# A change to a kernel

A Trainium2 kernel in raw Bass. Each change is traced through the code before it is run; then its result is given, and at the end why.

## The kernel

This version passes the check below. Parts that the changes do not touch are left out, as marked.

~~~python
import itertools
from contextlib import ExitStack, contextmanager
import concourse.bass as bass
from concourse import mybir
F32 = mybir.dt.float32
BF16 = mybir.dt.bfloat16
I32 = mybir.dt.int32
U32 = mybir.dt.uint32
U8 = mybir.dt.uint8
ALU = mybir.AluOpType
ACT = mybir.ActivationFunctionType
AX = mybir.AxisListType
P = 128
B, S, D = 32, 32, 512
# ... lines 15 to 22 left out
BANK = 512
# ... lines 24 to 49 left out
    def add(self, k=1):
# ... lines 51 to 55 left out
def rounds(eng, n, per):
    starts = [c.n for c, _ in per]
# ... lines 58 to 76 left out
class Attention:
    def __init__(self, name, dh, loads, cross=False, gated=False, rope=False):
# ... lines 79 to 81 left out
        self.halves = self.width // BANK
# ... lines 83 to 93 left out
def build(nc, t):
    with ExitStack() as ctx:
# ... lines 96 to 108 left out
        ident = sb("ident", P)
        psum = ctx.enter_context(nc.psum_tensor("psum", [P, 8 * BANK], F32))[:, :]
        bank = [psum[:, n * BANK:(n + 1) * BANK] for n in range(8)]
        PROJ, SCORE, TP = 0, 2, 6
# ... lines 113 to 177 left out
        logit1, prob1, ranked1, chosen1, place1 = (some(EXPERTS1) for _ in range(5))
        selb1, cumb1 = (some(EXPERTS1).bitcast(BF16)[:, 0:EXPERTS1] for _ in range(2))
# ... lines 180 to 188 left out
        y_d = nc.dram_tensor("expert_results", (BLOCKS1 * P, D), F32, kind="Internal").ap()
        plast_d = nc.dram_tensor("last_key_probs", (B, H * S), F32, kind="Internal").ap()
        noted_d = nc.dram_tensor("noted_slots", (CAP * EXPERTS, 3), F32, kind="Internal").ap()
        vrw_d = nc.dram_tensor("rest_rows", (B, D), F32, kind="Internal").ap()
        s_x0, s_x = sem("x_tile0_loaded"), sem("x_loaded")
        s_ident, s_const = sem("identity_loaded"), sem("constants_loaded")
        s_w = {n: sem("loaded_" + n) for n in ("q0", "k0", "v0", "o0", "bias_qk0", "bias_vo0", "qkv0", "gate0", "out0", "tables0", "iota128",
                                         "k1", "v1", "q1", "o1", "ctx_last", "bias_q1", "bias1", "bo1", "rope", "alibi", "aq1", "ak1", "av1", "ao1",
                                         "tables1", "experts1")}
        s_ctxh, s_tail_used = sem("ctx_head_loaded"), sem("ctx_tail_summed")
        s_tail = [sem("ctx_tail_even_loaded"), sem("ctx_tail_odd_loaded")]
        s_vrw_d, s_vrw = sem("rest_rows_written"), sem("rest_rows_loaded")
        s_ready = sem("small_tables_ready")
        s_xn = sem("xn_ready")
        s_proj, s_proj_free = sem("projection_full"), sem("projection_taken")
        s_tp, s_tp_free = sem("transposed_full"), sem("transposed_taken")
        s_s, s_sm, s_p = sem("scores_full"), sem("scores_masked"), sem("probs_ready")
        s_gate = sem("gate_ready")
        s_e, s_pt = sem("exponentials_ready"), sem("probs_turned")
        s_o, s_o_ready = sem("output_full"), sem("output_ready")
        s_end = {n: sem("finished_" + n) for n in ("xattn0", "attn0", "moe0", "xattn1", "attn1")}
        s_out = sem("stored")
        s_xn_d, s_x_d, s_x_back = sem("xn_rows_written"), sem("x_rows_written"), [sem("x_tile0_back"), sem("x_back")]
        s_logit, s_exp, s_sel = sem("logits_ready"), sem("routing_exp_ready"), sem("choice_ready")
        s_ew = [sem(f"expert_weights_{j}") for j in range(SLOTS)]
        s_onehot, s_idx, s_slot = sem("onehot_ready"), sem("slots_full"), sem("slots_ready")
        s_gather = [sem("gathered_even"), sem("gathered_odd")]
        s_xgt, s_xgt_free = sem("slots_turned"), sem("slots_turned_taken")
        s_g, s_gu, s_gtanh, s_h = sem("gate_full"), sem("up_full"), sem("expert_tanh_ready"), sem("hidden_ready")
        s_y, s_y_ready = sem("down_full"), sem("down_ready")
        s_scatter = sem("scattered")
        s_onehotT, s_late = sem("late_onehot_ready"), sem("late_rows_full")
        s_ctxT = [sem("ctx_columns_even"), sem("ctx_columns_odd")]
        s_ctxr = [sem("ctx_rows_even"), sem("ctx_rows_odd")]
        s_held = sem("held")
        s_unfilled, s_notes, s_noted_d, s_noted = sem("slots_unfilled"), sem("notes_ready"), sem("notes_written"), sem("notes_loaded")
        s_pcol, s_plast_d, s_plast = sem("last_key_ready"), sem("last_key_probs_written"), [sem("last_key_probs_even"), sem("last_key_probs_odd")]
        s_wmat, s_final = sem("expert_shares_ready"), sem("tile_final")
        s_xr = sem("routed_rows_normalised")
        s_xn2, s_sel1, s_place1 = sem("rows_normalised"), sem("choice1_ready"), sem("places_ready")
        s_zeros, s_cleared, s_scat1 = sem("zeros_ready"), sem("expert_rows_cleared"), sem("expert_rows_scattered")
        s_table, s_whole, s_yplace = sem("block_table_ready"), sem("last_tile_final"), sem("result_places_ready")
        s_xg1 = [sem(f"block_rows_{j}") for j in range(AHEAD)]
        s_y1 = [sem(f"block_results_stored_{j}") for j in range(3)]
        s_bias, s_bias_taken = sem("bias_full"), sem("bias_taken")
        s_yg = [sem(f"results_gathered_{j}") for j in range(SPARSE)]
        xattn0 = Attention("xattn0", DH, {"q": "q0", "k": "k0", "v": "v0", "out": "o0"}, cross=True)
        attn0 = Attention("attn0", DH, {"q": "qkv0", "gate": "gate0", "out": "out0"}, gated=True)
        attn1 = Attention("attn1", D // H, {"q": "aq1", "k": "ak1", "v": "av1", "out": "ao1"}, rope=True)
        weights = {(attn1, "q"): awq1, (attn1, "k"): awk1, (attn1, "v"): awv1, (attn1, "out"): awo1, (xattn0, "q"): wq0, (xattn0, "k"): wk0, (xattn0, "v"): wv0,
                   (xattn0, "out"): wo0, (attn0, "gate"): wgate0, (attn0, "out"): wout0}
        for n, which in enumerate("qkv"):
            weights[attn0, which] = wqkv0[:, n * W:(n + 1) * W]
        block = ctx.enter_context(nc.Block())
        CROSS_PROJ = 3 + H // 2
        CROSS_TILE = CROSS_PROJ + SEQS * KD + 3
        CROSS_TP = 2 * SEQS + 2 + H // 2
        def pe_project(pe, c, emit, banks=2):
            wait(pe, s_proj_free, c.proj.value(banks - 1))
            emit(bank[PROJ + c.proj.n % banks]).then_inc(s_proj, 1)
            c.proj.add()
        def pe_project_act(pe, c, emit):
            wait(pe, s_tp_free, c.tp.value(1))
            emit(bank[TP + c.tp.n % 2]).then_inc(s_tp, 1)
            c.tp.add()
        def pe_transpose(pe, c, pieces):
            wait(pe, s_tp_free, c.tp.value(1))
            to = bank[TP + c.tp.n % 2]
            for j, src in enumerate(pieces):
                done = nc.tensor.transpose(to[:, j * P:(j + 1) * P], src, ident[:, :])
            done.then_inc(s_tp, 1)
            c.tp.add()
        def pe_turn_xn(pe, c, parts, banks=2):
            c.xn.add()
            wait(pe, s_xn, c.xn.value())
            n = KD // parts
            for part in range(parts):
                def emit(to):
                    for j in range(n):
                        at = (part * n + j) * P
# ... lines 269 to 274 stand in the diff
            for part in range(2):
                pe_transpose(pe, c, [rows[:, (part * 2 + j) * P:(part * 2 + j + 1) * P] for j in range(2)])
            return c.tp.value()
        def router_logits(pe, c, turned):
            wait(pe, s_tp_free, turned)
            def emit(to):
                for j in range(KD):
                    done = nc.tensor.matmul(to[:, 0:EXPERTS], xrT[:, j * P:(j + 1) * P],
                                            router0[:, j * EXPERTS:(j + 1) * EXPERTS], start=(j == 0), stop=(j == KD - 1))
                return done
            pe_project(pe, c, emit)
        def slot_positions(pe, c):
            c.sel.add()
            wait(pe, s_sel, c.sel.value())
            def emit(to):
                nc.tensor.matmul(to[:, 0:EXPERTS], tri, selb, start=True, stop=False)
                return nc.tensor.matmul(to[:, 0:EXPERTS], ones, cumb, start=False, stop=True)
            pe_project(pe, c, emit)
        def turn_rows(pe, c, i):
            c.xn2.add()
            wait(pe, s_xn2, c.xn2.value())
            for part in range(2):
                pe_transpose(pe, c, [xn2[:, i * D + (part * 2 + j) * P:i * D + (part * 2 + j + 1) * P] for j in range(2)])
            return c.tp.value()
        def choice_logits(pe, c, turned):
            wait(pe, s_tp_free, turned)
            def emit(to):
                for j in range(KD):
                    done = nc.tensor.matmul(to[:, 0:EXPERTS1], xn2T[:, j * P:(j + 1) * P],
                                            router1[:, j * EXPERTS1:(j + 1) * EXPERTS1], start=(j == 0), stop=(j == KD - 1))
                return done
            pe_project(pe, c, emit)
        def positions_in_experts(pe, c):
            c.sel1.add()
            wait(pe, s_sel1, c.sel1.value())
            def emit(to):
                nc.tensor.matmul(to[:, 0:EXPERTS1], tri1, selb1, start=True, stop=False)
                return nc.tensor.matmul(to[:, 0:EXPERTS1], ones1, cumb1, start=False, stop=True)
            pe_project(pe, c, emit)
        def attention_pe(pe, st, c, following=None, entered=False):
            def turn_xn():
                c.xn.add()
                wait(pe, s_xn, c.xn.value())
                n = KD // st.parts
                for part in range(st.parts):
                    pe_transpose(pe, c, [xn[:, (part * n + j) * P:(part * n + j + 1) * P] for j in range(n)])
            def project(which, first=False, st=st):
                if first and which in st.loads:
                    pe.wait_ge(s_w[st.loads[which]], 16)
                src = ctxh if st.cross and which in "kv" else xnT
                if st.cross and which == "k":
                    c.ctxh.add(16)
                    wait(pe, s_ctxh, c.ctxh.value())
                w = weights[st, which].rearrange("p (k n) -> p k n", k=KD)
                for half_ in range(st.halves):
                    def turned(to):
                        for n in range(4):
                            at = half_ * BANK + n * P
                            for j in range(KD):
                                done = nc.tensor.matmul(to[:, n * P:(n + 1) * P], w[:, j, at:at + P],
                                                        src[:, j * P:(j + 1) * P], start=(j == 0), stop=(j == KD - 1))
                        return done
                    def plain(to):
                        for j in range(KD):
                            done = nc.tensor.matmul(to, src[:, j * P:(j + 1) * P], w[:, j, half_ * BANK:(half_ + 1) * BANK],
                                                    start=(j == 0), stop=(j == KD - 1))
                        return done
                    emit = turned if which in st.turned else plain
                    (pe_project_act if which in st.by_act else pe_project)(pe, c, emit)
            def queries_keys(first=False, st=st):
                wait(pe, s_tp_free, c.tp.value())
                project("q", first, st)
                project("k", first, st)
            def turn_rotated(src, taken):
                wait(pe, s_proj_free, taken)
                pe_transpose(pe, c, [src[:, j * P:(j + 1) * P] for j in range(4)])
                return pe, s_tp_free, c.tp.value()
            def rest_keys(taken):
                turn_rotated(q, taken)
                return turn_rotated(k, taken)
            def scores(turned):
# ... lines 356 to 358 left out
                for ch in range(st.chunks):
                    for r in range(st.rows):
                        rows = slice(r * st.dh, (r + 1) * st.dh)
                        for b in range(SEQS):
                            own = slice(ch * P + b * S, ch * P + (b + 1) * S)
                            done = nc.tensor.matmul(bank[SCORE + r][b * S:(b + 1) * S, ch * S:(ch + 1) * S],
# ... lines 365 to 374 left out
            def values():
# ... lines 376 to 378 left out
                for ch in range(st.chunks):
                    for b in range(SEQS):
                        own = slice(b * S, (b + 1) * S)
                        for r in range(st.rows):
                            h, n = ch * st.rows + r, r * st.chunks + ch
                            done = nc.tensor.matmul(bank[SCORE + b][r * st.dh:(r + 1) * st.dh, ch * S:(ch + 1) * S],
# ... lines 385 to 399 left out
                    pe_project(pe, c, emit)
            def rest_values():
                pe.wait_ge(s_tail_used, B)
                w = wv0.rearrange("p (k n) -> p k n", k=KD)
                def emit(to):
                    for j in range(KD):
                        for g in range(4):
                            done = nc.tensor.matmul(to[g * B:(g + 1) * B, 0:HD // 4], csum[:, j * B:(j + 1) * B],
                                                    w[:, j, g * HD // 4:(g + 1) * HD // 4], start=(j == 0), stop=(j == KD - 1))
                    return done
                pe_project(pe, c, emit)
            def turn_rest():
                wait(pe, s_proj_free, c.proj.value(2))
                def emit(to):
                    for j in range(2):
                        done = nc.tensor.transpose(to[:, j * P:(j + 1) * P], vrest[:, j * P:(j + 1) * P], ident)
                    return done
                pe_project(pe, c, emit)
            def rest_out():
                wait(pe, s_proj_free, c.proj.value())
                w = wo0.rearrange("p (k n) -> p k n", k=HD // P)
                def emit(to):
                    for j in range(HD // P):
                        for g in range(4):
                            at = (j % 2) * P + j // 2 * B
                            done = nc.tensor.matmul(to[g * B:(g + 1) * B, 0:P], vrestT[:, at:at + B],
                                                    w[:, j, g * P:(g + 1) * P], start=(j == 0), stop=(j == HD // P - 1))
                    return done
                pe_project(pe, c, emit)
            def tile(rest=False, turn=True, route=None):
                queries_keys()
                values()
                if rest:
                    rest_values()
                turned = second(rows=None if route is None else turn_routed(pe, c))
                if rest:
                    turn_rest()
                scores(turned)
                if rest:
                    rest_out()
                if turn:
                    turn_xn()
                project_out()
                if route is not None:
                    slot_positions(pe, c)
            def rotary():
                turn_xn()
                queries_keys(True)
                taken = c.proj.value()
                project("v", True)
                turned = rest_keys(taken)
                turn_xn()
                scores(turned)
                pe.wait_ge(s_w[st.loads["out"]], 16)
                for i in range(TILES - 2):
                    queries_keys()
                    taken_q, taken_k = c.proj.value(1), c.proj.value()
                    values()
                    project("v")
                    turn_rotated(q, taken_q)
                    project_out(range(0, 1))
                    turned = turn_rotated(k, taken_k)
                    turn_xn()
                    if i == 1:
                        pe.wait_ge(s_w["tables1"], 16 * TABLES1)
                    if i >= 1:
                        rows = turn_rows(pe, c, i - 1)
                    project_out(range(1, 2))
                    if i >= 2:
                        positions_in_experts(pe, c)
                    scores(turned)
                    if i >= 1:
                        choice_logits(pe, c, rows)
                queries_keys()
                taken = c.proj.value()
                values()
                project("v")
                turned = rest_keys(taken)
                positions_in_experts(pe, c)
                rows = turn_rows(pe, c, TILES - 3)
# ... lines 480 to 491 stand in the diff
                return rotary()
            if not entered:
                turn_xn()
                queries_keys(True)
            turned = second(True)
            scores(turned)
            turn_xn()
            pe.wait_ge(s_w[st.loads["out"]], 16)
            counts = [(c.xn, 1), (c.proj, st.per_proj), (c.tp, st.per_tp), (c.pt, 1), (c.o, 1)]
            if st.cross:
                counts += [(c.ctxh, 16)]
            if st.gated:
                tile()
                pe.wait_ge(s_w["tables0"], 16 * TABLES0)
                with rounds(pe, TILES - 3, counts + [(c.xr, 1), (c.sel, 1)]):
                    tile(route=0)
                tile(turn=False, route=0)
                values()
                project_out()
                return
            with rounds(pe, TILES - 3, counts):
                tile()
            tile(rest=True)
            tile()
            queries_keys(True, following)
            values()
            project_out()
# ... lines 519 to 528 stand in the diff
                wait(pe, s_slot, ROUND * r + e)
                info = slotinfo.rearrange("p (t e n) -> p t e n", t=SOUGHT, e=EXPERTS)
                for j in range(SOUGHT):
                    at = ROUND * r + e
                    if isinstance(at, int):
                        rhs = info[:, j, at, :]
                    else:
                        rhs = slotinfo[:, bass.ds(at * INFO + j * EXPERTS * INFO, INFO)]
                    done = nc.tensor.matmul(bank[7][:, 0:INFO], onehot[e % 2][:, j * CAP:(j + 1) * CAP], rhs,
                                            start=(j == 0), stop=(j == SOUGHT - 1))
                done.then_inc(s_idx, 1)
            def turn(e, r):
                wait(pe, s_gather[e % 2], 64 * r + 16 * (e // 2) + 16)
                wait(pe, s_xgt_free, ROUND * r + e)
                for j in range(KD):
                    done = nc.tensor.transpose(bank[4][:, j * P:(j + 1) * P], xg[e % 2][:, j * P:(j + 1) * P], ident)
                done.then_inc(s_xgt, 1)
            def gate_up(e, r):
                wait(pe, s_ew[e % SLOTS], 32 * r + 16 * (e // SLOTS) + 16)
                wait(pe, s_xgt_free, ROUND * r + e + 1)
                for m in range(2):
                    w = slots[e % SLOTS][:, m * KD * INTER:(m + 1) * KD * INTER]
                    to = bank[e % 2 * 2 + m]
                    for n in range(INTER // P):
                        for j in range(KD):
                            at = j * INTER + n * P
                            done = nc.tensor.matmul(to[:, n * P:(n + 1) * P], w[:, at:at + P],
                                                    xgT[e % 2][:, j * P:(j + 1) * P], start=(j == 0), stop=(j == KD - 1))
                    done.then_inc([s_g, s_gu][m], 1)
            def down(e, r):
                wait(pe, s_h, ROUND * r + e + 1)
                w = slots[e % SLOTS][:, 2 * KD * INTER:]
                for j in range(INTER // P):
# ... lines 562 to 570 stand in the diff
            def eight(r, final):
                for e in range(ROUND):
                    if not (final and e >= ROUND - 1):
                        gate_up(e + 1, r)
                    if not (final and e >= ROUND - 2):
                        turn(e + 2, r)
                    if not (final and e >= ROUND - 4):
                        slots_of(e + 4, r)
                    down(e, r)
            with pe.Fori(0, EXPERTS // ROUND - 1) as r:
                eight(r, False)
            eight(EXPERTS // ROUND - 1, True)
            pe.wait_ge(s_onehotT, LATE)
            for n in range(LATE):
                pe.wait_ge(s_y_ready, EXPERTS - LATE + n + 1)
                done = nc.tensor.matmul(bank[4], onehotT[n], y[n], start=(n == 0), stop=(n == LATE - 1))
            done.then_inc(s_late, 1)
        def cross_pe(pe, c):
            qpv = qp.rearrange("p (c b n) -> p c b n", c=KD, b=SEQS)
            utv = ut.rearrange("p (c h n) -> p c h n", c=KD, h=H)
            def project_q(behind):
                wait(pe, s_proj_free, c.proj.value(behind))
                w = wq1.rearrange("p (k n) -> p k n", k=KD)
                for half_ in range(2):
                    def emit(to):
                        for j in range(KD):
                            done = nc.tensor.matmul(to, xnT[:, j * P:(j + 1) * P], w[:, j, half_ * BANK:(half_ + 1) * BANK],
                                                    start=(j == 0), stop=(j == KD - 1))
                        return done
                    pe_project(pe, c, emit)
            def turn_q(behind=0):
                for half_ in range(2):
                    wait(pe, s_proj_free, c.proj.value(behind + 1 - half_))
                    pe_transpose(pe, c, [q1[:, (half_ * 4 + j) * P:(half_ * 4 + j + 1) * P] for j in range(4)])
            def queries_wk():
                turned = c.tp.value(1), c.tp.value()
                for pair in range(H // 2):
                    if pair % 4 == 0:
                        wait(pe, s_tp_free, turned[pair // 4])
                    wait(pe, s_proj_free, c.proj.value(1))
                    wait(pe, s_tp_free, c.tp.value(1))
                    for j in range(KD):
                        at = pair * D + j * P
                        for off, to in ((0, bank[PROJ + c.proj.n % 2]), (DH, bank[TP + c.tp.n % 2])):
                            done = nc.tensor.matmul(to[:, j * P:(j + 1) * P], wk1[off:off + DH, at:at + P],
                                                    qT1[off:off + DH, pair * P:(pair + 1) * P], start=True, stop=True)
                            if j == KD - 1:
                                done.then_inc(s_tp if off else s_proj, 1)
                    c.proj.add()
                    c.tp.add()
            def scores(b, rows=range(4), early=False):
                if rows[0] == 0:
                    c.ctxT[b % 2].add(16)
                    wait(pe, s_ctxT[b % 2], c.ctxT[b % 2].value())
                for rt in rows:
                    if early:
                        wait(pe, s_e, c.e.value(3 - rt))
                    for j in range(KD):
                        done = nc.tensor.matmul(bank[SCORE + rt][:, 0:NCTX], qpv[:, j, b, rt * P:(rt + 1) * P],
                                                ctxT[b % 2][:, j * NCTX:(j + 1) * NCTX], start=(j == 0), stop=(j == KD - 1))
                    done.then_inc(s_s, 1)
            def turn_weights(meanwhile):
                c.p.add(4)
                wait(pe, s_p, c.p.value())
                for kc in range(2):
                    pe_transpose(pe, c, [p1[:, rt * NCTX + kc * P:rt * NCTX + (kc + 1) * P] for rt in range(4)])
                    if kc == 0:
                        meanwhile()
            def mix(b, turned):
                c.ctxr[b % 2].add(16)
                wait(pe, s_ctxr[b % 2], c.ctxr[b % 2].value())
                wait(pe, s_tp_free, turned)
                for j in range(KD):
                    def emit(to):
                        for kc in range(2):
                            at = kc * D + j * P
                            done = nc.tensor.matmul(to, ctxr[b % 2][:, at:at + P], pT1[:, kc * 4 * P:(kc + 1) * 4 * P],
                                                    start=(kc == 0), stop=(kc == 1))
                        return done
                    pe_project(pe, c, emit)
            def mix_last(turned, between):
                b = SEQS - 1
                c.ctxr[b % 2].add(16)
                wait(pe, s_ctxr[b % 2], c.ctxr[b % 2].value())
                def product(to, j, kc):
                    at = kc * D + j * P
                    return nc.tensor.matmul(to, ctxr[b % 2][:, at:at + P], pT1[:, kc * 4 * P:(kc + 1) * 4 * P],
                                            start=(kc == 0), stop=(kc == 1))
                wait(pe, s_tp_free, turned[0])
                pair = [bank[PROJ + (c.proj.n + j) % 2] for j in range(2)]
                for j in range(2):
                    wait(pe, s_proj_free, c.proj.value(1 - j))
                    product(pair[j], j, 0)
                wait(pe, s_tp_free, turned[1])
                for j in range(2):
                    product(pair[j], j, 1).then_inc(s_proj, 1)
                    c.proj.add()
                for j in range(2, KD):
                    if j == KD - 1:
                        between()
                    def emit(to):
                        product(to, j, 0)
                        return product(to, j, 1)
                    pe_project(pe, c, emit)
            def out_heads(half_):
                w = wv1.rearrange("p (k n) -> p k n", k=KD)
                def emit(to):
                    for pair in range(half_ * 4, half_ * 4 + 4):
                        for j in range(KD):
                            for r in range(2):
                                h = pair * 2 + r
                                done = nc.tensor.matmul(to[r * DH:(r + 1) * DH, pair % 4 * P:(pair % 4 + 1) * P],
                                                        w[:, j, h * DH:(h + 1) * DH], utv[:, j, h, :],
                                                        start=(j == 0), stop=(j == KD - 1))
                    return done
                pe_project(pe, c, emit)
            def project_out():
                w = wo1.rearrange("p (k n) -> p k n", k=HD // P)
                halves = c.proj.value(1), c.proj.value()
                def emit(to):
                    for j in range(HD // P):
                        if j % 4 == 0:
                            wait(pe, s_proj_free, halves[j // 4])
                        done = nc.tensor.matmul(to, oT1[:, j * P:(j + 1) * P], w[:, j, :],
                                                start=(j == 0), stop=(j == HD // P - 1))
                    return done
                pe_project(pe, c, emit)
            def tile(final):
                for b in range(SEQS - 1):
                    c.e.add(4)
                    if b == 0:
                        scores(1, range(0, 2), True)
                        turn_weights(lambda: scores(1, range(2, 3)))
                    else:
                        turn_weights(lambda: scores(b + 1, range(0, 1)))
                    turned = c.tp.value()
                    scores(b + 1, range(3 if b == 0 else 1, 4))
                    mix(b, turned)
                c.e.add(4)
                turn_weights(lambda: None if final else pe_turn_xn(pe, c, 1))
                mix_last((c.tp.value(1), c.tp.value()), lambda: None if final else project_q(KD - 1))
                mixed = c.proj.value()
                if not final:
                    turn_q(1)
                    queries_wk()
                wait(pe, s_proj_free, mixed)
                out_heads(0)
                if not final:
                    wait(pe, s_proj_free, c.proj.value(1))
                    wait(pe, s_tp_free, c.tp.value())
                    scores(0)
                out_heads(1)
                project_out()
# ... lines 724 to 729 stand in the diff
            queries_wk()
            wait(pe, s_proj_free, c.proj.value())
            wait(pe, s_tp_free, c.tp.value())
            scores(0)
            pe.wait_ge(s_w["o1"], 16)
            with rounds(pe, TILES - 1, [(c.xn, 1), (c.proj, CROSS_TILE), (c.tp, CROSS_TP), (c.p, 4 * SEQS), (c.e, 4 * SEQS),
                                        *[(n, 16 * SEQS // 2) for n in c.ctxT + c.ctxr]]):
                tile(False)
            tile(True)
        def moe1_pe(pe, c, turned):
            def count_chosen(to):
                return nc.tensor.matmul(to[:, 0:EXPERTS1], ones1, cumb1, start=True, stop=True)
            def whole(e):
                def emit(to):
                    for j in range(KD):
                        done = nc.tensor.matmul(to, xn2T[:, j * P:(j + 1) * P], wexp1[:, e * W1 + j * D:e * W1 + (j + 1) * D],
                                                start=(j == 0), stop=(j == KD - 1))
                    return done
                pe_project(pe, c, emit)
            def turn_block(k):
                pe.wait_ge(s_xg1[k % AHEAD], 16 * (k // AHEAD + 1))
                pe_transpose(pe, c, [xgk[k % AHEAD][:, j * P:(j + 1) * P] for j in range(KD)])
                return c.tp.value()
            def one_block(k, turned):
                wait(pe, s_tp_free, turned)
                def emit(to):
                    for j in range(KD):
                        done = nc.tensor.matmul(to, xgkT[k % 2][:, j * P:(j + 1) * P], wexp1[:, bass.ds(where[k] + j * D, D)],
                                                start=(j == 0), stop=(j == KD - 1))
                    return done
                pe_project(pe, c, emit)
            def biases(group):
                pe.wait_ge(s_bias_taken, 4 * group)
                for r in range(4):
                    own = slice(r * S, (r + 1) * S)
                    nc.tensor.matmul(bank[SCORE + r], wT[own, group * P:(group + 1) * P], bexp[own, :],
                                     start=True, stop=True).then_inc(s_bias, 1)
            c.sel1.add()
            wait(pe, s_sel1, c.sel1.value())
            pe_project(pe, c, count_chosen)
            choice_logits(pe, c, turned)
            pe.wait_ge(s_w["experts1"], 16 * EXPERTS1)
            for e in range(FIRST1):
                whole(e)
            pe.wait_ge(s_table, 1)
            registers = [pe.alloc_register(f"block_expert_{k}") for k in range(BLOCKS1)]
            pe.load(registers, wfrom[0:1, :])
            where = [pe.snap(r, min_val=0, max_val=(EXPERTS1 - 1) * W1) for r in registers]
            turned = turn_block(0)
            for k in range(BLOCKS1):
                if k + 1 < BLOCKS1:
                    following = turn_block(k + 1)
                one_block(k, turned)
                turned = following
                if k == 0:
                    pe.wait_ge(s_wmat, 1)
                    pe_transpose(pe, c, [wmat[:, j * P:(j + 1) * P] for j in range(2)])
                    shares = c.tp.value()
                if k in (2, 5):
                    wait(pe, s_tp_free, shares)
                    biases(k // 3)
            for e in range(FIRST1, EXPERTS1):
                whole(e)
        def inverse_root(dve, var, root, step):
            nc.vector.tensor_scalar(root.bitcast(I32), var.bitcast(I32), -0.5, SEED, ALU.mult, ALU.add)
            for share in SHARES:
                dve.drain()
                nc.vector.scalar_tensor_tensor(step, root, var, root, ALU.mult, ALU.mult)
                dve.drain()
                nc.vector.scalar_tensor_tensor(root, step, 3.0 * share * share, root, ALU.subtract, ALU.mult)
            dve.drain()
        def layernorm(dve, i, to=xn, ready=s_xn, written=lambda: None):
            xt = x[:, bass.ds(i * D, D)]
            dve.drain()
            nc.vector.bn_stats(stats, xt)
            dve.drain()
            nc.vector.bn_aggr(mv, stats)
            dve.drain()
            nc.vector.tensor_scalar(var, mv[:, 1:2], EPS, None, ALU.add)
            dve.drain()
# ... lines 810 to 827 left out
        def dve_take(dve, c, op, banks=2):
            c.proj.add()
            wait(dve, s_proj, c.proj.value())
            op(bank[PROJ + (c.proj.n - 1) % banks]).then_inc(s_proj_free, 1)
# ... lines 832 to 937 left out
        def attention_dve(dve, st, c):
            def take(which, then=lambda: None):
                for half_ in range(st.halves):
                    part = slice(half_ * BANK, (half_ + 1) * BANK)
# ... lines 942 to 987 left out
            def shift_scores(i=None):
# ... lines 989 to 994 left out
                src = psum[:, SCORE * BANK:(SCORE + st.rows) * BANK].rearrange("p (r n) -> p r n", r=st.rows)[:, :, 0:st.chunks * S]
# ... lines 996 to 1025 left out
            def take_out():
                c.o.add(st.rows)
                wait(dve, s_o, c.o.value())
                src = psum[:, SCORE * BANK:(SCORE + SEQS) * BANK].rearrange("p (b n) -> p b n", b=SEQS)[:, :, 0:st.chunks * S]
# ... lines 1030 to 1183 left out
        def experts_dve(dve, c):
# ... lines 1185 to 1195 left out
            def answer(e, r, late=False):
# ... lines 1197 to 1199 left out
                src = bank[7]
# ... lines 1201 to 1219 left out
            def silu_up(e, r):
                wait(dve, s_gtanh, ROUND * r + e + 1)
                nc.vector.scalar_tensor_tensor(gtanh, gtanh, 1.0, bank[e % 2 * 2][:, 0:INTER], ALU.add, ALU.mult)
                dve.drain()
                wait(dve, s_gu, ROUND * r + e + 1)
                nc.vector.scalar_tensor_tensor(hid[e % 2], gtanh, 0.5, bank[e % 2 * 2 + 1][:, 0:INTER],
                                               ALU.mult, ALU.mult).then_inc(s_h, 1)
            def take_down(e, r):
                wait(dve, s_scatter, 128 * r + 16 * (e - 2) + 16)
                wait(dve, s_y, ROUND * r + e + 1)
                nc.vector.tensor_scalar(y[e % 2], bank[5 + e % 2], wslot[:, e % ROUND:e % ROUND + 1], None,
# ... lines 1231 to 1250 left out
        def cross_dve(dve, c):
            qpv = qp.rearrange("p (c b h n) -> p c b h n", c=KD, b=SEQS, h=H)
            utv = ut.rearrange("p (c h b n) -> p c h b n", c=KD, h=H, b=SEQS)
            def take_q():
                for half_ in range(2):
                    part = slice(half_ * BANK, (half_ + 1) * BANK)
# ... lines 1257 to 1271 left out
            def maxima(b):
                for rt in range(4):
                    c.s.add()
                    wait(dve, s_s, c.s.value())
                    nc.vector.tensor_reduce(negmax[:, rt:rt + 1], bank[SCORE + rt][:, 0:NCTX], AX.X, ALU.max, negate=True)
# ... lines 1277 to 1317 left out
            def take_heads(half_):
                part = slice(half_ * BANK, (half_ + 1) * BANK)
# ... lines 1320 to 1354 left out
            nc.vector.tensor_tensor(x[:, 0:D], x[:, 0:D], bank[4], ALU.add)
# ... lines 1356 to 1376 left out
        def moe1_dve(dve, c):
# ... lines 1378 to 1440 left out
            def take_biases(group):
                for r in range(4):
                    dve.wait_ge(s_bias, 4 * group + r + 1)
                    to = row(4 * group + r)
                    nc.vector.tensor_tensor(to, to, bank[SCORE + r], ALU.add).then_inc(s_bias_taken, 1)
# ... lines 1446 to 1474 left out
        def act_take(act, c, to, tanh=False, scale=None):
            c.tp.add()
            wait(act, s_tp, c.tp.value())
            src = bank[TP + (c.tp.n - 1) % 2][:, 0:to.free_size()]
# ... lines 1479 to 1495 left out
        def attention_act(act, st, c, entered=False):
# ... lines 1497 to 1500 left out
            def take_first():
                if st.gated:
                    for to, scale in ((qT, st.dh ** -0.5), (kT, None)):
                        for half_ in range(st.halves):
                            act_take(act, c, to[:, half_ * BANK:(half_ + 1) * BANK], scale=scale)
            def take_second():
                if st.gated:
                    wait(act, s_o_ready, c.o.value())
                    for half_ in range(st.halves):
                        act_take(act, c, gT[:, half_ * BANK:(half_ + 1) * BANK], tanh=True)
# ... lines 1511 to 1526 left out
            def rotary():
                own = [a.rearrange("p b (k n) -> p b k n", n=S) for a in (
                    psum[:, SCORE * BANK:(SCORE + SEQS) * BANK].rearrange("p (b n) -> p b n", b=SEQS)[:, :, 0:st.chunks * S],)][0]
# ... lines 1530 to 1592 left out
        def experts_act(act, c):
            def turned(e, r):
                wait(act, s_xgt, ROUND * r + e + 1)
                nc.scalar.copy(xgT[e % 2], bank[4]).then_inc(s_xgt_free, 1)
            def tanh(e, r):
                wait(act, s_h, ROUND * r + e)
                wait(act, s_g, ROUND * r + e + 1)
                nc.scalar.activation(gtanh, bank[e % 2 * 2][:, 0:INTER], ACT.Tanh, scale=0.5).then_inc(s_gtanh, 1)
# ... lines 1601 to 1612 left out
        def cross_act(act, c):
            qpv = qp.rearrange("p (c b h n) -> p c b h n", c=KD, b=SEQS, h=H)
            def turned(to):
                for half_ in range(2):
                    act_take(act, c, to[:, half_ * BANK:(half_ + 1) * BANK])
            def take_queries():
                for h in range(1, H, 2):
                    c.tp.add()
                    wait(act, s_tp, c.tp.value())
                    src = bank[TP + (c.tp.n - 1) % 2]
                    nc.scalar.copy(qpv[:, :, :, h, :], src.rearrange("p (c b n) -> p c b n", c=KD, b=SEQS)).then_inc(s_tp_free, 1)
            def exps():
                c.sm.add()
                wait(act, s_sm, c.sm.value())
                for rt in range(4):
                    nc.scalar.activation(p1[:, rt * NCTX:(rt + 1) * NCTX], bank[SCORE + rt][:, 0:NCTX], ACT.Exp,
# ... lines 1629 to 1670 left out
        def _(pe):
# ... lines 1672 to 1681 left out
        def _(dve):
# ... lines 1683 to 1693 left out
        def _(act):
# ... lines 1695 to 1703 left out
        def _(pool):
# ... lines 1705 to 1770 left out
        def _(sp):
# ... lines 1772 to 1781 left out
            sp.dma_start(ident, t["ident"]).then_inc(s_ident, 16)
# ... lines 1783 to 1935 left out
def kernel(**inputs):
# ... lines 1937 to 1948 left out
    arrays = {
# ... lines 1950 to 1958 left out
        "ident": np.eye(P, dtype=np.float32), "mask_causal": mask_causal,
# ... lines 1960 to 2007 left out
~~~

## The check

Each version is built for the chip and then run in the instruction-level simulator with its race detector on. The run must end, and the outputs must be finite and agree with the reference within bounds. A version can fail by a data race, a semaphore race, a deadlock, NaN or inf, wrong values, a read of memory that it has not written, or a refusal by the build. The simulator fills memory that was never written with NaN and refuses most reads of bytes that still belong to an earlier tile.

## Change 1, to the kernel above

~~~diff
--- before.py
+++ after.py
@@ -269,6 +269,9 @@
                         done = nc.tensor.transpose(to[:, j * P:(j + 1) * P], xn[:, at:at + P], ident[:, :])
                     return done
                 pe_project(pe, c, emit, banks)
+        def stay_busy(n):
+            for _ in range(n):
+                nc.tensor.matmul(bank[PROJ][:, BANK - P:], ident, ident, start=True, stop=True)
         def turn_routed(pe, c, rows=xr):
             c.xr.add()
             wait(pe, s_xr, c.xr.value())
@@ -480,12 +483,16 @@
                 scores(turned)
                 project_out()
                 choice_logits(pe, c, rows)
+                stay_busy(10)
                 values()
+                stay_busy(2)
                 project_out()
                 rows = turn_rows(pe, c, TILES - 2)
                 positions_in_experts(pe, c)
                 choice_logits(pe, c, rows)
+                stay_busy(9)
                 rows = turn_rows(pe, c, TILES - 1)
+                stay_busy(9)
                 positions_in_experts(pe, c)
                 return rows
             if st.rope:
@@ -519,10 +526,14 @@
         def route_pe(pe, c):
             turned = turn_routed(pe, c)
             router_logits(pe, c, turned)
+            stay_busy(7)
             turned = turn_routed(pe, c, xr_last)
+            stay_busy(4)
             slot_positions(pe, c)
             router_logits(pe, c, turned)
+            stay_busy(14)
             slot_positions(pe, c)
+            stay_busy(11)
         def experts_pe(pe, c):
             def slots_of(e, r):
                 wait(pe, s_onehot, ROUND * r + e + 1)
@@ -562,9 +573,13 @@
                     done = nc.tensor.matmul(bank[5 + e % 2], hid[e % 2][:, j * P:(j + 1) * P], w[:, j * D:(j + 1) * D],
                                             start=(j == 0), stop=(j == INTER // P - 1))
                 done.then_inc(s_y, 1)
-            for e in range(3):
+            slots_of(0, 0)
+            for e in range(1, 3):
+                stay_busy(4)
                 slots_of(e, 0)
+            stay_busy(6)
             turn(0, 0)
+            stay_busy(4)
             gate_up(0, 0)
             slots_of(3, 0)
             turn(1, 0)
@@ -724,6 +739,7 @@
             c.e.add(TILES * (2 + 1))
             for name in ("q1", "k1", "v1"):
                 pe.wait_ge(s_w[name], 16)
+            stay_busy(16)
             pe_turn_xn(pe, c, 1)
             project_q(0)
             turn_q()
~~~

### Trace

1. Hunks in order.
 - Hunk 1 adds `stay_busy(n)`: n matmuls of `ident` by `ident` into `bank[PROJ][:, BANK - P:]`. PROJ is 0, so this is bank 0, columns 384 to 511, all 128 partitions, `start=True`. It has no wait and no increment.
 - Hunk 2, the end of `rotary`: 10 after the first `choice_logits`, 2 after `values()`, and 9 and 9 around the last `turn_rows`.
 - Hunk 3, `route_pe`: 7, 4, 14 and 11 around the routing products.
 - Hunk 4, the start of `experts_pe`: `slots_of(0, 0)` is peeled from the loop, with 4 and 4 before the next two, then 6 and 4 around `turn(0, 0)`.
 - Hunk 5, `cross_pe`: 16 before `pe_turn_xn(pe, c, 1)`.

2. Operands. `ident` has 128 partitions and 128 columns, and `transpose(..., ident[:, :])` already reads it on PE. Output and operand shapes are 128 by 128, within one bank, and TensorE may write there. Every new call follows attention phases that have already transposed with `ident`. The `s_ident` wait itself is in omitted lines, but those earlier reads need it too. No NaN source appears, because the product is the identity matrix and the load precedes it.

3. Accumulation bits. The Trainium skill's PSUM page says `start` (first_mm) clears the bits of the whole 2 KiB bank in the quadrants written. Is any bank 0 group open at a call? `choice_logits`, `router_logits` and `slot_positions` all end with `stop` before returning, and so does each `slots_of` in bank 7. No group is split by a call, so no sum is lost.

4. Peeling of `slots_of`. Before: e = 0, 1, 2. After: e = 0, then 1, 2. The calls and the waits `wait(pe, s_onehot, ROUND * r + e + 1)` stay the same. No deadlock arises, since `stay_busy` waits on nothing and no counter changes.

5. Hunk 5, bank 0 before the cross phase. Its last expert user is `gate_up(62)` into `bank[0]`. `silu_up(62)` reads it and then increments `s_h` to 63, and ACT's `tanh(62)` comes before that through `s_gtanh`. PE's `down(63)` waits for `s_h` at 64. All bank 0 reads are therefore complete. The DVE's later `bank[4]` read is in another bank, so the 16 matmuls are ordered.

6. Hunk 4, start of the experts. Is bank 0 still being read? The last projections are those of `route_pe`. `pe_project` waits `c.proj.value(banks - 1)`, so with two banks it proves only that all but the newest projection were taken before the current one is issued. After the final `slot_positions`, the last two projections may both be unread, one of them in bank 0. The `s_onehot` wait of `slots_of(0, 0)` probably lies after the DVE has taken the positions; the producer is omitted. The calls in `experts_pe` may be ordered by it.

7. Hunk 3, `route_pe`. Give `router_logits` index n. Its wait is `s_proj_free >= n-1` in its own counting, so projection n-1 may also be untaken. Then `stay_busy(7)` issues with no wait. One of n-1 and n is in bank 0.
 - If n is in bank 0, DVE reads `to[:, 0:EXPERTS]` there through `dve_take` once `s_proj` arrives, while PE writes columns 384 to 511 of the same bank and the same partitions.
 - If n-1 is in bank 0, it is the last attention `project_out`. Its width is in the omitted lines 385 to 399. If it fills 512 columns, the bytes themselves overlap.

8. The pair `slot_positions` then `router_logits`, followed by `stay_busy(14)`, does not depend on any omitted width. Positions have index k and logits k+1. The logits' wait asks for projection k-1 to be taken and no more. One of the two is in bank 0 whatever the parity. Does any line make PE wait for the DVE to take it before the 14 matmuls? The next `s_proj_free` wait is in the following `slot_positions`, after them. Nothing printed orders the two.

9. Are the bytes disjoint there? Routing outputs occupy columns 0 to EXPERTS - 1. EXPERTS is in an omitted line, but it is far below 384 if 64 or so. So this is not a byte overlap. The PSUM page says two engines on one bank and quadrant at once raise `PSUM_COLLISION` even at disjoint columns, and that the guard must be by bank and quadrant. The check counts a PSUM bank conflict as a data race. Picking the last 128 columns avoids clobbering, but not this conflict.

10. Hunk 2, `rotary`. Let `project_out` end at index m and `choice_logits` take m+1. The latter waits only for m-1 to be taken. `stay_busy(10)` then writes bank 0, where m or m+1 sits unread or being read. Again there is no wait. If m is in bank 0 and covers columns 384 onward, the residual sum is overwritten. `project_out(range(0, 1))` and `range(1, 2)` suggest half-width pieces, which may stay below column 384; the omitted lines decide.

11. Later in the same tail: positions m+3 and logits m+4, then `stay_busy(9)`, `turn_rows` and `stay_busy(9)`. Logits m+4 waits for m+2 to be taken, so m+3 and m+4 may be outstanding and one is in bank 0. `turn_rows` waits on `s_xn2` and `s_tp_free`, and neither wait is on `s_proj_free`. For the first 9 the conflict stands by the printed waits. For the second 9, `s_xn2` may follow the DVE's takes; that order is omitted.

12. Weighing. Operands, the has_written bits, the peeled loop and the cross call close. The fault met first is in `route_pe`: PE writes bank 0 with no `s_proj_free` wait while the DVE can be reading a routing result in that bank. A possible byte overlap with an unread `project_out` stands beside it. If the detector compared bytes only and the project outputs were narrow, the version would pass, and this keeps the odds open. The forecast is a data race by PSUM bank conflict.

Verdict before the run: it fails with a data race (chance of passing: 42 in 100).

### Result

The version failed with a data race.

~~~text
PsumBankConflict: PSUM bank conflict (core 0): PE WRITE(psum) and the earlier DVE READ(psum) both use PSUM bank 0, partitions 0-31, and nothing orders them: the earlier instruction is DVE instruction #686 and engine PE is only synchronized with DVE instructions through #685.
Prior Instruction I-7437 : DVE TensorScalarPtr wait:S[projection_full]>=111 out=[dt.float32@x_set+3840:[[4096, 128], [1, 256]]] in=[dt.float32@psum_set:[[4096, 128], [1, 256]], 0.5, dt.float32@x_set+3840:[[4096, 128], [1, 256]]] op0=AluOpType.mult reverse0=False op1=AluOpType.add reverse1=False apply_transpose=False is_tensor_scalar_addr=False is_scalar_tensor_tensor=True is_tensor_tensor_scan=False negate_second_output=False  update:S[projection_taken]++1
Current Instruction I-2291 :  PE Matmult out=[dt.float32@psum_set+384:[[4096, 128], [1, 128]]] in=[dt.float32@ident_set:[[128, 128], [1, 128]], dt.float32@ident_set:[[128, 128], [1, 128]]] start_tensor_calc=True stop_tensor_calc=True tile_size=(128, 128) tile_position=(0, 0) 
~~~

## Trying a fix

Step 7, second branch: #686 takes `project_out`'s last half, product 111 in bank 0, 256 columns wide. PE has only #685 and `stay_busy(7)` writes +384. Bank 0 lacks a guard; SCORE, or TP behind `s_tp_free`, is idle without one. Steps 8, 10, 11 likewise.

~~~diff
--- before.py
+++ after.py
@@ -270,7 +270,7 @@
                     return done
                 pe_project(pe, c, emit, banks)
-        def stay_busy(n):
+        def stay_busy(n, at=SCORE):
             for _ in range(n):
-                nc.tensor.matmul(bank[PROJ][:, BANK - P:], ident, ident, start=True, stop=True)
+                nc.tensor.matmul(bank[at][:, BANK - P:], ident, ident, start=True, stop=True)
         def turn_routed(pe, c, rows=xr):
             c.xr.add()
@@ -484,12 +484,12 @@
                 project_out()
                 choice_logits(pe, c, rows)
-                stay_busy(10)
+                stay_busy(10, TP)
                 values()
-                stay_busy(2)
+                stay_busy(2, TP)
                 project_out()
                 rows = turn_rows(pe, c, TILES - 2)
                 positions_in_experts(pe, c)
                 choice_logits(pe, c, rows)
-                stay_busy(9)
+                stay_busy(9, TP)
                 rows = turn_rows(pe, c, TILES - 1)
                 stay_busy(9)
~~~

Bank 2 is read before the last `project_out` can use the attention output, and stays idle until `gate_up(1, 0)`; `s_h` at 64 covers the cross call. In `rotary`, bank 6 is free after `choice_logits` waits on `turned`. No wait is added, so no new deadlock. The risk is in left-out lines: the output-ready wait, or a transpose inside `project_out` or `scores`. A pass is likely. Chance of passing: 86 in 100.

The patched version passed the check.

The pass confirms that all the calls, in bank 2 or bank 6, are ordered under this check; it was not run on a chip. The patch cures the fault: it adds no wait and keeps every call and count. No run tested one hunk alone. That SCORE is "idle without one" does not hold in `rotary` after `values()` until its result is taken, hence TP at the call there. That bank 6 is free at the TP calls rests on the left-out lines of `scores`, `values` and `project_out`. At the route calls, the first expert calls and the last call in `rotary` it rests on a guess at a left-out output wait. The cross call does not need EXPERTS to be 64: the last `down` waits for `s_h` at the number of experts, whatever it is.

## Why change 1 failed

The rule is by bank and partitions, and the Trainium skill's PSUM page agrees: two engines on one bank and quadrant collide at disjoint columns too, and colliding reads mostly return wrong data. A chip would be harmed when the two overlap. Before the change, every write to bank 0 in `route_pe` went through `pe_project`, whose wait covers that bank's previous reader.

The trace in hindsight. The forecast was right. Step 7 decided it, with the bank rule of step 9. Step 12 is false in "reading a routing result in that bank": the reported read is a `project_out` result added into `x`. Step 11's "positions m+3 and logits m+4" is likely m+4 and m+5, since the reported piece is 256 wide and `project_out()` likely makes two; its argument stands. The result settles step 7's width doubt: there is no byte overlap; for attn1 in step 10 this is only likely. Step 5 assumed 64 experts and step 9 guessed the routing width, both left out. Step 6's "the last two projections may both be unread" is likely false: the final `slot_positions` waits on `s_sel`, and the choice it signals needs the last logits to have been read. The final positions may still be unread. The races of steps 8, 10 and 11 were never reported by a run; the patched version has none of them, as its filler leaves bank 0.

To carry over. When filler matmuls are added into a PSUM bank that another engine uses, check that something orders them after that engine's last access to the same bank and quadrants, and before its next one. Unused columns do not help, and of a double-buffered ring's two banks its wait covers only the one it fills next.
